# Gated cross-attention with residual, then a top-two capacity-limited mixture-of-experts feed-forward layer

A Trainium2 kernel in raw Bass, and a series of changes to it. Each change is traced through the code, then its result is given.

The kernel works through 2048 tokens in four chunks of 512 and eight head pairs per chunk. TensorE makes the transposes, queries, scores and value products, ScalarE the exponentials and most PSUM evacuations, VectorE the normalisations, row maxima and low-order bf16 remainders, and gpsimd the `pow` steps, the adds of `boB` and the indirect DMAs. While chunk `c` is attended, the queries of `c + 1` are prepared and the output projection and routing of `c - 1` are finished. Routed tokens are scattered into `rows`, where each of eight experts owns `CAP` = 538 slots, and the experts then run with weights in two slots chosen by parity, their results being scattered into `out`. Counting semaphores order everything: a producer increments on completion, and a consumer waits for a count computed from chunk, pair, expert or tile.

## The inputs

The reference program's inputs, by name, type and shape:

~~~text
x: float32 [2, 1024, 256]
ctx_1024: float32 [2, 154, 256]
mask_1x1xSxS2_ik1: int32 [1, 1, 1024, 154]
g_xattn: float32 [1]
g_ffn: float32 [1]
L0_xattn_Wq: float32 [256, 256]
L0_xattn_bq: float32 [256]
L0_xattn_Wk: float32 [256, 256]
L0_xattn_bk: float32 [256]
L0_xattn_Wv: float32 [256, 256]
L0_xattn_bv: float32 [256]
L0_xattn_Wo: float32 [256, 256]
L0_xattn_bo: float32 [256]
L0_ffn_Wg: float32 [256, 8]
L0_ffn_W1: float32 [8, 256, 1024]
L0_ffn_b1: float32 [8, 1024]
L0_ffn_W2: float32 [8, 1024, 256]
L0_ffn_b2: float32 [8, 256]
~~~

## The kernel

This version passes the check below. Parts that the changes do not touch are left out, as marked.

~~~python
from contextlib import ExitStack
import numpy as np
import concourse.bass as bass
from concourse import mybir
F32 = mybir.dt.float32
BF16 = mybir.dt.bfloat16
I32 = mybir.dt.int32
U32 = mybir.dt.uint32
ALU = mybir.AluOpType
ACT = mybir.ActivationFunctionType
AX = mybir.AxisListType
B, S, D = 2, 1024, 256
KEYS = 154
HEADS, DK = 16, 16
E, HID = 8, 1024
TOK = B * S
CAP = -(-(TOK * 2 * 105) // (E * 100))
EPS = 1e-5
BIG = float(2.0 ** 100)
P = 128
KD = D // P
PAIRS = HEADS // 2
QC = 512
NCH = TOK // QC
QT = QC // P
ROWS = 103
PK = 3 * ROWS
VW = 66
NT = TOK // P
XW = 260
SLOT = 108
ST5 = 5
LAST = CAP - 4 * SLOT
NSLOT = E * CAP
HM = HID // P
CA = 270
CB = CAP - CA
MX, SC, PVB, MISC = (0, 1), (2, 3, 4), 5, (6, 7)
H_BANK, Y_BANK, T_BANK = (0, 1, 2, 3), (4, 5), (6, 7)
# ... lines 40 to 47 left out
def post_uses(c, j):
    steps = {1: [("at", c, 0), ("at", c, 1)], 2: [("wo", c, 0), ("wo", c, 1)],
             4: [("x2t", c, 0), ("x2t", c, 1)], 5: [("lg", c)], 6: [("pos", c)]}
    if j is None:
        return [u for s in sorted(steps) for u in steps[s]]
    return steps.get(j, [])
# ... lines 54 to 61 left out
def bcast(row, n):
    return row.rearrange("(o d) -> o d", o=1).to_broadcast([n, row.shape[0]])
def hi(ap):
    v = ap.bitcast(BF16)
    n = len(v.shape)
    if n == 2:
        return v[:, 1::2]
    if n == 3:
        return v[:, :, 1::2]
    return v[:, :, :, 1::2]
def build(nc, a):
    ctx = ExitStack()
    with ctx:
        def sb(name, shape, dt):
            return ctx.enter_context(nc.sbuf_tensor(name, shape, dt))
        def sem(name):
            return ctx.enter_context(nc.semaphore(name))
        def sems(name, n):
            return [sem(f"{name}{i}") for i in range(n)]
        ps = ctx.enter_context(nc.psum_tensor("ps", [P, 8, 512], F32))
        kq = [nc.dram_tensor(n, (D, 2 * KEYS), BF16, kind="Internal").ap() for n in ("k_high", "k_low")]
        qd = [nc.dram_tensor(n, (D, TOK), BF16, kind="Internal").ap() for n in ("q_high", "q_low")]
        rows = nc.dram_tensor("expert_rows", (NSLOT + 2 * TOK, XW), F32, kind="Internal").ap()
# ... lines 85 to 88 left out
        onesb = sb("onesb", [P, P], BF16)
        small = sb("small", [P, 128], F32)
        tokid = sb("tokid", [P, NT], I32)
        dumpf = sb("dumpf", [P, 2, NT], F32)
        b1T = sb("b1T", [P, E * HM], F32)
        b1c = sb("b1c", [P, 2, HM], F32)
        b2B = sb("b2B", [P, E * D], F32)
        bvB = sb("bvB", [P, D], F32)
        boB = sb("boB", [P, D], F32)
        wgf = sb("wgf", [P, KD, E], F32)
        wg16 = sb("wg16", [P, KD, 2 * E], BF16)
        wq = sb("wq", [P, KD, D], F32)
        wk = sb("wk", [P, KD, D], F32)
        wv = sb("wv", [P, KD, D], F32)
        wo = sb("wo", [P, KD, D], F32)
        wql = sb("wql", [P, KD, D], BF16)
        wol = sb("wol", [P, KD, D], BF16)
        bq, bk = small[:, 0:2], small[:, 2:4]
        tgx, tgf = small[:, 6:7], small[:, 7:8]
# ... lines 108 to 155 left out
        posk = sb("posk", [P, 2, QT], F32)
        keep = sb("keep", [P, 2, QT], F32)
        dst = sb("dst", [P, 2, QT], F32)
        dsti = sb("dsti", [P, 2, NT], I32)
        gd = sb("gd", [P, QT], F32)
        gx = sb("gx", [P, QT], F32)
        gr = sb("gr", [P, QT], F32)
        w1 = sb("w1", [P, 2, KD, HID], F32)
        w2 = sb("w2", [P, 2, HM, D], F32)
        s_const, s_ctx, s_wqo = sem("s_const"),  sem("s_ctx"), sem("s_wqo")
        s_x = sems("s_xin", NCH)
        s_cpool = sem("s_cpool")
        s_mask = sem("s_mask")
        s_setup = sem("s_setup")
        s_zero = sem("s_zero")
        s_tanh = sem("s_tanh")
        s_dve = sem("s_dve")
        s_kh = sem("s_kh")
        s_kl = sem("s_kl")
# ... lines 175 to 206 left out
        def released(name):
            kind, c = name[0], name[1]
            k = name[2] if len(name) > 2 else 0
            return {"k": (s_kl, c + 1), "v": (s_vf, c + 1), "xt": (s_xt, KD * c + k + 1), "q": (s_ql, KD * c + k + 1),
                    "m": (s_m0, c + 1), "at": (s_att, KD * c + k + 1), "wo": (s_x2, 2 * c + k + 1),
                    "x2t": (s_x2t, KD * c + k + 1), "lg": (s_lg, c + 1), "pos": (s_pmk, c + 1)}[kind]
        def bank(name):
            return ps[:, MISC[turns[name][0]], :]
        def wait_full(eng, name):
            b, n = turns[name]
            eng.wait_ge(full[b], n + 1)
        def second_done(eng, it, par):
            u = ST5 * par + ST5 - 1
            eng.wait_ge(y_full[u % 2], it * ST5 + (u // 2 + 1))
        def before(it, par):
            return (it, 0) if par else (it - 1, 1)
        def first(it, par):
            return isinstance(it, int) and it == 0 and par == 0
        def constants(eng):
            eng.wait_ge(s_const, 16 * 5)
            eng.wait_ge(s_cpool, 16 * 5)
        block = ctx.enter_context(nc.Block())
        def view(name, base, shape, dt, at=0):
            t = base[:]
            n = len(t.shape)
            if n == 3:
                t = t.rearrange("p a b -> p (a b)")
            elif n == 4:
                t = t.rearrange("p a b c -> p (a b c)")
            t = t.bitcast(dt)
            size = int(np.prod(shape[1:]))
            assert at + size <= t.shape[1], (name, size, t.shape)
            t = t[0:shape[0], at:at + size]
            if len(shape) == 3:
                t = t.rearrange("p (a b) -> p a b", a=shape[1])
            elif len(shape) == 4:
                t = t.rearrange("p (a b c) -> p a b c", a=shape[1], b=shape[2])
            return t
# ... lines 245 to 254 left out
        def hrow(m):
            return hbuf[:, m, :] if m < 7 else hb7[:, :]
        def load_weights(q, par, e):
            q.dma_start(w1[:, par], a["W1"][bass.ds(e * D, D), :].rearrange("(k p) h -> p k h", p=P)).then_inc(s_w[par], 16)
            q.dma_start(w2[:, par], a["W2"][bass.ds(e * HID, HID), :].rearrange("(m p) d -> p m d", p=P)).then_inc(s_w[par], 16)
        @block.sync
        def _(sp):
            sp.dma_start(idf[:], a["ident"]).then_inc(s_const, 16)
            sp.dma_start(trif[:], a["before"]).then_inc(s_const, 16)
            sp.dma_start(small[:], a["small"]).then_inc(s_const, 16)
            sp.dma_start(bvB[:], bcast(a["bv"], P)).then_inc(s_const, 16)
            sp.dma_start(boB[:], bcast(a["bo"], P)).then_inc(s_const, 16)
            sp.dma_start(wk[:], a["WkT"].rearrange("(k p) n -> p k n", p=P)).then_inc(s_ctx, 16)
            sp.dma_start(ctxT[:], a["ctxT"].rearrange("(k p) b n -> p k b n", p=P)).then_inc(s_ctx, 16)
            sp.dma_start(wv[:], a["WvT"].rearrange("(k p) n -> p k n", p=P)).then_inc(s_ctx, 16)
            for c in range(NCH):
                sp.dma_start(x[:, c * QT:(c + 1) * QT, :],
                             a["x"][c * QC:(c + 1) * QC, :].rearrange("(t p) d -> p t d", p=P)).then_inc(s_x[c], 16)
                if c == 0:
                    sp.dma_start(wq[:], a["WqT"].rearrange("(k p) n -> p k n", p=P)).then_inc(s_wqo, 16)
                    sp.dma_start(mqi[:], a["mask"].rearrange("(t p) k -> p t k", p=P)).then_inc(s_mask, 16)
                    sp.dma_start(mti[0:ROWS], a["maskT"].rearrange("(t p) q -> p t q", p=ROWS)).then_inc(s_mask, 16)
                    sp.dma_start(wo[:], a["WoT"].rearrange("(k p) n -> p k n", p=P)).then_inc(s_wqo, 16)
            sp.wait_ge(s_kl, 2)
            for hl_ in range(2):
# ... lines 280 to 291 left out
            def q_bounce(c):
# ... lines 293 to 297 left out
                if c >= 2:
                    sp.wait_ge(sc_full[2], (c - 1) * PAIRS)
                for g in range(3):
                    sp.dma_start(qs[g * 32:(g + 1) * 32, c % 2],
                                 qd[1 if g == 1 else 0][:, c * QC:(c + 1) * QC].rearrange("(j r) n -> r j n", r=32)
                                 ).then_inc(s_qin, 16)
            def m_spread(c):
                sp.wait_ge(s_m0, c + 1)
                one = qs[96:128, c % 2, 0:1, :]
                sp.dma_start(qs[96:128, c % 2, 1:PAIRS, :], one.to_broadcast([32, PAIRS - 1, QC])).then_inc(s_mrep, 16)
            def x2_out(c):
                sp.wait_ge(s_x2, 2 * (c + 1))
                sp.dma_start(a["out"][c * QC:(c + 1) * QC, :].rearrange("(t p) d -> p t d", p=P),
                             x2[:]).then_inc(s_x2out, 16)
# ... lines 312 to 321 left out
            def load_rows(e, par):
                sp.dma_start(xg[:, par, 0:4, :],
                             rows[bass.ds(e * CAP, 4 * SLOT), :].rearrange("(t p) c -> p t c", p=SLOT)
                             ).then_inc(s_xg[par], 16)
                sp.dma_start(xg[0:LAST, par, 4, :], rows[bass.ds(e * CAP + 4 * SLOT, LAST), :]).then_inc(s_xg[par], 16)
            sp.wait_ge(s_disp, 16 * 2 * NT)
            for par in range(2):
                load_rows(par, par)
            def next_loads(it, par):
                e = it * 2 + par
                second_done(sp, it, par)
                load_weights(sp, par, e + 2)
                sp.wait_ge(s_add, (e + 1) * (16 * ST5))
                load_rows(e + 2, par)
            with sp.Fori(0, E // 2 - 1) as it:
                next_loads(it, 0)
                next_loads(it, 1)
            sp.wait_ge(s_add, 16 * ST5 * E)
        @block.gpsimd
        def _(pool):
            pool.dma_start(b1T[:], a["b1T"]).then_inc(s_cpool, 16)
            pool.dma_start(b2B[:], bcast(a["b2"], P)).then_inc(s_cpool, 16)
            pool.dma_start(tokid[:], a["tokid"]).then_inc(s_cpool, 16)
            pool.dma_start(dumpf[:], a["dump"]).then_inc(s_cpool, 16)
            pool.dma_start(wgf[:], a["Wg"].rearrange("(k p) e -> p k e", p=P)).then_inc(s_cpool, 16)
            pool.memset(ks[:].rearrange("p b j k -> p (b j k)").bitcast(U32), 0).then_inc(s_zero, 1)
            pool.memset(mp[:].rearrange("p a b -> p (a b)").bitcast(U32), 0).then_inc(s_zero, 1)
            pool.memset(vs[:].rearrange("p b t j v -> p (b t j v)").bitcast(U32), 0).then_inc(s_zero, 1)
            pool.memset(carry[:].bitcast(U32), 0).then_inc(s_zero, 1)
            constants(pool)
            def rsqrt(c, src, out, ready, done):
                pool.wait_ge(ready, c + 1)
                pool.tensor_tensor(out[:], src[:], half, ALU.pow).then_inc(done, 1)
            def add_bias(c):
                pool.wait_ge(s_xn, QT * (c + 1))
                if c == 0:
                    pool.wait_ge(s_setup, 1)
                for i in range(QT):
                    pool.tensor_tensor(x[:, c * QT + i, :], x[:, c * QT + i, :], boB[:], ALU.add).then_inc(s_xb, 1)
            def ids(c):
                if c >= 2:
                    pool.wait_ge(s_disp, 16 * 2 * QT * (c - 1))
                v = xs[:, c % 2, :, D:D + 1].bitcast(I32)
                pool.tensor_copy(v, tokid[:, c * QT:(c + 1) * QT].unsqueeze(2)).then_inc(s_ids, 1)
            def dispatch(c):
                pool.wait_ge(s_dst, c + 1)
                if c == 0:
                    pool.wait_ge(s_empty, 16 * E)
                pool.wait_ge(s_ids, c + 1)
                for i in range(QT):
                    for k in range(2):
                        t = c * QT + i
                        pool.indirect_dma_start(
                            out=rows, out_offset=bass.IndirectOffsetOnAxis(ap=dsti[:, k, t:t + 1].bitcast(U32), axis=0),
                            in_=xs[:, c % 2, i, :], in_offset=None).then_inc(s_disp, 16)
            rsqrt(0, ve, rstd, s_ve, s_rstd)
            pool.dma_start(a["out"][TOK:TOK + CAP, :], a["empty"][:, 0:D]).then_inc(s_dump, 16)
            for e in range(E):
                pool.dma_start(rows[e * CAP:(e + 1) * CAP, :], a["empty"]).then_inc(s_empty, 16)
            rsqrt(1, ve, rstd, s_ve, s_rstd)
            ids(0)
            ids(1)
            add_bias(0)
            add_bias(1)
            for c in range(NCH):
                if c + 2 < NCH:
                    rsqrt(c + 2, ve, rstd, s_ve, s_rstd)
                    add_bias(c + 2)
                if c >= 1:
                    rsqrt(c - 1, ve2, rstd2, s_ve2, s_rstd2)
                    dispatch(c - 1)
                    if c + 1 < NCH:
                        ids(c + 1)
            rsqrt(NCH - 1, ve2, rstd2, s_ve2, s_rstd2)
            dispatch(NCH - 1)
            pool.wait_ge(s_x2out, 16 * NCH)
            pool.wait_ge(s_dump, 16)
            for e in range(E):
                if e >= 1:
                    pool.wait_ge(s_add, e * 16 * ST5)
                for t in range(ST5):
                    n = SLOT if t < 4 else LAST
                    pool.wait_ge(s_y, e * ST5 + t + 1)
                    pool.indirect_dma_start(
                        out=a["out"], out_offset=bass.IndirectOffsetOnAxis(
# ... lines 407 to 409 left out
        def _(act):
            def q_high(c):
                for f in range(KD):
                    wait_full(act, ("q", c, f))
                    if f == 0 and c >= 1:
                        act.wait_ge(s_qout, 32 * c)
                    act.activation(qhl[:, 0, f, :], bank(("q", c, f)), ACT.Identity,
                                   bias=bq[:, f:f + 1]).then_inc(s_qh, 1)
            def turn(name, out, done, c, readers=()):
                for k in range(KD):
                    wait_full(act, (name, c, k))
                    if k == 0:
                        for s, v in readers:
                            act.wait_ge(s, v)
                    act.activation(out[:, k, :], bank((name, c, k)), ACT.Copy).then_inc(done, 1)
            def m_rows(c):
                wait_full(act, ("m", c))
                if c >= 2:
                    act.wait_ge(sc_full[2], (c - 1) * PAIRS)
                act.activation(qs[96:128, c % 2, 0, :], bank(("m", c)).bitcast(BF16)[96:128, 0:QC],
                               ACT.Copy).then_inc(s_m0, 1)
            def logits(c):
                wait_full(act, ("lg", c))
                if c >= 1:
                    act.wait_ge(s_gd, c)
                act.activation(lg16[:].rearrange("p t e -> p (t e)"), bank(("lg", c))[:, 0:QT * 2 * E],
                               ACT.Copy).then_inc(s_lg, 1)
            def gate_exp(c):
                act.wait_ge(s_gd, c + 1)
                act.activation(gx[:], gd[:], ACT.Exp).then_inc(s_gx, 1)
            def exps(c, j):
                n = c * PAIRS + j
                for t in range(3):
                    act.wait_ge(sc_full[t], n + 1)
                    if t == 0 and n >= 2:
                        act.wait_ge(pv_full, n - 1)
                    act.activation(p32[0:ROWS, n % 2, t, :], ps[0:ROWS, SC[t], :], ACT.Exp,
                                   scale=float(DK) ** -0.5).then_inc(sc_free[t], 1)
            def pv_out(c, j):
                n = c * PAIRS + j
                act.wait_ge(pv_full, n + 1)
                if j == 0 and c >= 1:
                    act.wait_ge(s_at, c)
                v = ou[:].rearrange("p (i j) v -> p i j v", i=QT)[:, :, j, :]
                act.activation(v, ps[:, PVB, 0:QT * VW].rearrange("p (i v) -> p i v", i=QT),
                               ACT.Copy).then_inc(pv_free, 1)
            def post(c, j):
                if j == 1:
                    turn("at", att, s_att, c, [(s_lg, c)] if c else ())
                if j == 4:
                    turn("x2t", x2t, s_x2t, c, [(s_x2, 2 * (c + 1))])
                if j == 5:
                    logits(c)
                if j == 6:
                    gate_exp(c)
            for par in range(2):
                load_weights(act, par, par)
            constants(act)
            act.activation(small[:, 6:8], small[:, 4:6], ACT.Tanh).then_inc(s_tanh, 1)
            for f in range(KD):
                wait_full(act, ("k", f))
                act.activation(khl[:, 0, f, :], bank(("k", f))[:, 0:2 * KEYS], ACT.Identity,
                               bias=bk[:, f:f + 1]).then_inc(s_kh, 1)
            turn("xt", xt, s_xt, 0)
            q_high(0)
            m_rows(0)
            for c in range(NCH):
                for j in range(PAIRS):
                    exps(c, j)
                    if c + 1 < NCH:
                        if j == 0:
                            turn("xt", xt, s_xt, c + 1, [(s_ql, 2 * (c + 1))])
                        if j == 1:
                            q_high(c + 1)
                    if c >= 1:
                        post(c - 1, j)
                    if j == 7 and c + 1 < NCH:
                        m_rows(c + 1)
                    if j >= 1:
# ... lines 489 to 492 left out
            def t_parts(it, par, k):
                u = 3 * par + k
                return u % 2, it * 3 + u // 2
# ... lines 496 to 508 left out
            def gelus(it, par):
# ... lines 510 to 512 left out
                for m in range(HM):
                    for ch in range(2):
# ... lines 515 to 519 left out
                        act.activation(hrow(m)[:, w], ps[:, H_BANK[b], 0:(CA if ch == 0 else CB)],
                                       ACT.Gelu_apprx_tanh, bias=b1c[:, par, m:m + 1]).then_inc(h_free[b], 1)
            def expert(it, par, last=False):
                gelus(it, par)
                if not last:
                    if par == 0:
                        turn_rows(it, 1)
                    else:
                        turn_rows(it + 1, 0)
# ... lines 529 to 537 left out
        def _(dve):
            own = [0]
            def link(ins):
                own[0] += 1
                ins.then_inc(s_dve, 1)
                dve.wait_ge(s_dve, own[0])
            def mark(ins):
                own[0] += 1
                ins.then_inc(s_dve, 1)
            def settle():
                dve.wait_ge(s_dve, own[0])
            def lown(eng_out, full_):
                return dve.tensor_tensor(eng_out, full_, hi(full_), ALU.subtract)
            def norm(c, src, st, mvt, vet, rs, out, s_v_, s_r, s_out):
# ... lines 552 to 556 left out
                settle()
                dve.tensor_scalar(vet[:].unsqueeze(2), mvt[:, :, 1:2], EPS, None, ALU.add).then_inc(s_v_, 1)
                dve.wait_ge(s_r, c + 1)
                for i in range(QT):
                    dve.tensor_scalar(out(i), src(i), mvt[:, i, 0:1], rs[:, i:i + 1], ALU.subtract,
                                      ALU.mult).then_inc(s_out, 1)
            def norm_x(c):
                dve.wait_ge(s_x[c], 16)
                if c >= 1:
                    dve.wait_ge(full[turns[("xt", c - 1, 1)][0]], turns[("xt", c - 1, 1)][1] + 1)
                norm(c, lambda i: x[:, c * QT + i, :], st6, mv, ve, rstd, lambda i: xn[:, i, :], s_ve, s_rstd, s_xn)
            def low_xt(c):
                dve.wait_ge(s_xt, 2 * (c + 1))
                lown(xtl[:], xt[:]).then_inc(s_xtl, 1)
            def q_low(c):
                for f in range(KD):
                    dve.wait_ge(s_qh, 2 * c + f + 1)
                    dve.scalar_tensor_tensor(out=qhl[:, 1, f, :], in0=bank(("q", c, f)), scalar=bq[:, f:f + 1],
                                             in1=qhl[:, 0, f, :], op0=ALU.add, op1=ALU.subtract).then_inc(s_ql, 1)
            def maxes(c, js):
                for j in js:
                    for i in range(QT):
# ... lines 579 to 583 left out
            def m_halves(c):
# ... lines 585 to 588 left out
                else:
                    dve.wait_ge(s_m0, c)
                link(dve.tensor_copy(mp[:, :, 96:112], nm[:]))
                dve.tensor_tensor(mp[:, :, 112:128], nm[:], mp[:, :, 96:112], ALU.subtract).then_inc(s_mp, 1)
            def lows(c, j):
                n = c * PAIRS + j
                for t in range(3):
                    dve.wait_ge(sc_free[t], n + 1)
                lown(pl[:, n % 2], p32[0:ROWS, n % 2]).then_inc(s_pl, 1)
            def attend(c):
                dve.wait_ge(pv_free, (c + 1) * PAIRS)
                if c >= 1:
                    dve.wait_ge(full[turns[("at", c - 1, 1)][0]], turns[("at", c - 1, 1)][1] + 1)
# ... lines 602 to 608 left out
            def low_att(c):
                dve.wait_ge(s_att, 2 * (c + 1))
                lown(atl[:], att[:]).then_inc(s_atl, 1)
# ... lines 612 to 623 left out
            def norm_x2(c):
                dve.wait_ge(s_x2, 2 * (c + 1))
                if c >= 2:
                    dve.wait_ge(s_disp, 16 * 2 * QT * (c - 1))
                norm(c, lambda i: x2[:, i, :], st62, mv2, ve2, rstd2, lambda i: xs[:, c % 2, i, 0:D],
                     s_ve2, s_rstd2, s_xs)
            def low_x2(c):
                dve.wait_ge(s_x2t, 2 * (c + 1))
                lown(x2l[:], x2t[:]).then_inc(s_x2l, 1)
# ... lines 633 to 677 left out
            def post(c, j):
                if j == 0:
                    attend(c)
                if j == 1:
                    low_att(c)
                if j == 2:
                    residual(c)
                    norm_x2(c)
                if j == 4:
                    low_x2(c)
                if j == 5:
                    choose(c)
                if j == 6:
                    place(c)
# ... lines 692 to 696 left out
            dve.tensor_scalar(boB[:], boB[:], tgx, None, ALU.mult).then_inc(s_setup, 1)
            settle()
            for f in range(KD):
                dve.wait_ge(s_kh, f + 1)
                dve.scalar_tensor_tensor(out=khl[:, 1, f, :], in0=bank(("k", f))[:, 0:2 * KEYS], scalar=bk[:, f:f + 1],
                                         in1=khl[:, 0, f, :], op0=ALU.add, op1=ALU.subtract).then_inc(s_kl, 1)
            norm_x(0)
            dve.wait_ge(s_zero, 3)
            for i in range(6):
                b, t = i // 3, i % 3
                settle()
                wait_full(dve, ("v", i))
                dve.tensor_tensor(vf[:], bank(("v", i))[0:ROWS, 0:D], bvB[0:ROWS, :],
                                  ALU.add).then_inc(s_vf, 1)
                dve.wait_ge(s_vf, i + 1)
                for h in range(2):
                    mine = small[0:ROWS, 16 + 3 * h + t:17 + 3 * h + t]
                    v = vf[:].rearrange("p (j h d) -> p j h d", h=2, d=DK)[:, :, h, :]
                    o = vs[:, b, t, :, 32 * h:32 * h + 32].rearrange("p j (l d) -> p j l d", l=2)
                    link(dve.tensor_scalar(o[:, :, 0, :], v, mine, None, ALU.mult))
                    mark(dve.scalar_tensor_tensor(out=o[:, :, 1, :], in0=v, scalar=mine, in1=o[:, :, 0, :],
                                                  op0=ALU.mult, op1=ALU.subtract))
                    dve.tensor_copy(vs[:, b, t, :, 64 + h], mine.to_broadcast([ROWS, PAIRS])).then_inc(s_v, 1)
            dve.wait_ge(s_wqo, 32)
            mark(lown(wql[:], wq[:]))
            mark(lown(wol[:], wo[:]))
# ... lines 723 to 749 left out
            for j in range(PAIRS):
                post(NCH - 1, j)
            def weight_part(par, g):
                k, h = g // 4, (g % 4) * (HID // 4)
                lown(w1l[:, par, k, h:h + HID // 4], w1[:, par, k, h:h + HID // 4]).then_inc(s_wl, 1)
                lown(w2l[:, par, g, :], w2[:, par, g, :]).then_inc(s_wl, 1)
            def low_rows(it, par):
                e = it * 2 + par
                for k in range(3):
                    u = 3 * par + k
                    dve.wait_ge(t_free[u % 2], it * 3 + (u // 2 + 1))
                lown(xgl[:], xgt[:]).then_inc(s_xgl, 1)
            def low_hidden(it, par, m):
                e = it * 2 + par
                for ch in range(2):
                    dve.wait_ge(h_free[(2 * m + ch) % 4], e * 4 + (m // 2 + 1))
                lown(hl[:, m, :], hrow(m)).then_inc(s_hl, 1)
            def row_weights(it, par):
                e = it * 2 + par
                dve.wait_ge(s_xg[par], it * 32 + 32)
                if not (isinstance(e, int) and e == 0):
                    dve.wait_ge(s_y, e * ST5)
                for n, t0, t1 in ((SLOT, 0, 4), (LAST, 4, 5)):
                    dve.tensor_tensor(wt[0:n, t0:t1], xg[0:n, par, t0:t1, D + 3],
                                      rank[0:n, bass.ds(e, 1)].to_broadcast([n, t1 - t0]), ALU.is_equal).then_inc(s_wt, 1)
                dve.wait_ge(s_wt, e * 6 + 2)
                for n, t0, t1 in ((SLOT, 0, 4), (LAST, 4, 5)):
                    dve.tensor_tensor(wt[0:n, t0:t1], wt[0:n, t0:t1], xg[0:n, par, t0:t1, D + 2],
                                      ALU.mult).then_inc(s_wt, 1)
                dve.wait_ge(s_wt, e * 6 + 4)
                for n, t0, t1 in ((SLOT, 0, 4), (LAST, 4, 5)):
                    dve.tensor_tensor(wt[0:n, t0:t1], wt[0:n, t0:t1], xg[0:n, par, t0:t1, D + 1],
                                      ALU.add).then_inc(s_wt, 1)
                dve.wait_ge(s_wt, e * 6 + 6)
            def outputs(it, par):
                e = it * 2 + par
                for t in range(ST5):
                    n = SLOT if t < 4 else LAST
                    u = ST5 * par + t
                    dve.wait_ge(y_full[u % 2], it * 5 + (u // 2 + 1))
                    if t == 0 and not (isinstance(e, int) and e == 0):
                        dve.wait_ge(s_add, e * (16 * ST5))
                    dve.tensor_tensor(yb[0:n, t, :], ps[0:n, Y_BANK[u % 2], 0:D], b2B[0:n, bass.ds(e * D, D)],
                                      ALU.add).then_inc(y_free[u % 2], 1)
                    dve.wait_ge(y_free[u % 2], it * 5 + (u // 2 + 1))
                    dve.tensor_scalar(yb[0:n, t, :], yb[0:n, t, :], wt[0:n, t:t + 1], None, ALU.mult).then_inc(s_y, 1)
            def expert(it, par, last=False):
                if not last:
                    o = 1 - par
                    dve.wait_ge(s_w[o], (it + par) * 32 + 32)
                    if not first(it, par):
                        second_done(dve, *before(it, par))
                for m in range(HM):
                    low_hidden(it, par, m)
                    if not last:
                        weight_part(1 - par, m)
                row_weights(it, par)
                if not last:
                    low_rows(it + par, 1 - par)
                outputs(it, par)
            dve.wait_ge(s_w[0], 32)
            for g in range(8):
                weight_part(0, g)
            low_rows(0, 0)
            expert(0, 0)
            expert(0, 1)
            with dve.Fori(1, E // 2 - 1) as it:
                expert(it, 0)
                expert(it, 1)
            expert(E // 2 - 1, 0)
            expert(E // 2 - 1, 1, last=True)
        @block.tensor
        def _(pe):
            def begin(name):
                if last_use[name]:
                    pe.wait_ge(*released(last_use[name]))
                return bank(name)
            def finish(name, mm):
                mm.then_inc(full[turns[name][0]], 1)
            def transposes(name, c, src):
                for k in range(KD):
# ... lines 831 to 834 left out
            def product3(out, lhs, rhs, parts):
                n = 0
                for k in range(parts):
                    lh, ll = lhs(k)
                    rh, rl = rhs(k)
                    for l, r in ((lh, rh), (lh, rl), (ll, rh)):
                        mm = pe.matmul(out, l, r, start=(n == 0), stop=(n == 3 * parts - 1))
                        n += 1
                return mm
            def queries(c):
                pe.wait_ge(s_xtl, c + 1)
                for f in range(KD):
                    o = begin(("q", c, f))
                    w = slice(f * P, (f + 1) * P)
                    mm = product3(o, lambda k: (hi(wq[:, k, w]), wql[:, k, w]),
                                  lambda k: (hi(xt[:, k, :]), xtl[:, k, :]), KD)
                    finish(("q", c, f), mm)
            def score_rows(c, js):
                b = c // (NCH // B)
                for j in js:
                    for i in range(QT):
                        n = (c * PAIRS + j) * QT + i
                        if n >= 2:
                            pe.wait_ge(mx_free[n % 2], n // 2)
                        o = ps[:, MX[n % 2], 0:2 * KEYS]
                        qt = (c * QT + i) % (S // P)
                        pe.matmul(o.rearrange("p (h k) -> p h k", h=2), idb[:],
                                  mq[:, qt:qt + 1, :].to_broadcast([P, 2, KEYS]), start=True, stop=False)
                        pe.matmul(o, qs[0:96, c % 2, j, i * P:(i + 1) * P], ks[0:96, b, j, 0:2 * KEYS],
                                  start=False, stop=True).then_inc(mx_full[n % 2], 1)
            def shift_rows(c):
                pe.wait_ge(s_mp, c + 1)
                o = begin(("m", c)).bitcast(BF16)
                for i in range(QT):
                    mm = pe.transpose(o[:, i * P:(i + 1) * P], mp[:, i, :], idb[:])
                finish(("m", c), mm)
            def scores(c, j):
                n = c * PAIRS + j
                b = c // (NCH // B)
                q0 = (c * QC) % S
                for t in range(3):
                    if n >= 1:
                        pe.wait_ge(sc_free[t], n)
                    o = ps[0:ROWS, SC[t], :]
                    pe.matmul(o, idb[0:ROWS, 0:ROWS], mt[:, t, q0:q0 + QC], start=True, stop=False)
                    pe.matmul(o, ks[:, b, j, t * ROWS:(t + 1) * ROWS], qs[:, c % 2, j, :],
                              start=False, stop=True).then_inc(sc_full[t], 1)
            def values(c, j):
                n = c * PAIRS + j
                b = c // (NCH // B)
                pe.wait_ge(s_pl, n + 1)
                if n >= 1:
                    pe.wait_ge(pv_free, n)
                for i in range(QT):
                    q = slice(i * P, (i + 1) * P)
                    for t in range(3):
                        v = vs[:, b, t, j, :]
                        o = ps[:, PVB, i * VW:(i + 1) * VW]
                        pe.matmul(o, hi(p32[0:ROWS, n % 2, t, q]), v, start=(t == 0), stop=False)
                        mm = pe.matmul(o, pl[:, n % 2, t, q], v, start=False, stop=(t == 2))
                mm.then_inc(pv_full, 1)
            def post(c, j):
                if j == 1:
                    pe.wait_ge(s_at, c + 1)
                    v = at[:].rearrange("p (i j) h d -> p i (j h d)", i=QT)
                    transposes("at", c, lambda i, k: v[:, i, k * P:(k + 1) * P])
                if j == 2:
                    pe.wait_ge(s_atl, c + 1)
                    for g in range(2):
                        o = begin(("wo", c, g))
                        for u in range(2):
                            q = slice((2 * g + u) * P, (2 * g + u + 1) * P)
                            mm = product3(o[:, u * D:(u + 1) * D], lambda k: (hi(att[:, k, q]), atl[:, k, q]),
                                          lambda k: (hi(wo[:, k, :]), wol[:, k, :]), KD)
                        finish(("wo", c, g), mm)
                if j == 4:
                    pe.wait_ge(s_xs, QT * (c + 1))
                    transposes("x2t", c, lambda i, k: xs[:, c % 2, i, k * P:(k + 1) * P])
                if j == 5:
                    pe.wait_ge(s_x2l, c + 1)
                    o = begin(("lg", c))
                    for i in range(QT):
                        q = slice(i * P, (i + 1) * P)
                        for k in range(KD):
                            pe.matmul(o[:, i * 16:(i + 1) * 16], hi(x2t[:, k, q]), wg16[:, k, :],
                                      start=(k == 0), stop=False)
                            mm = pe.matmul(o[:, i * 16:(i + 1) * 16], x2l[:, k, q], wg16[:, k, :],
                                           start=False, stop=(k == KD - 1))
                    finish(("lg", c), mm)
                if j == 6:
                    pe.wait_ge(s_m12, c + 1)
                    o = begin(("pos", c))[:, 0:QT * E]
                    pe.matmul(o, trib[:], msum[:].rearrange("p t e -> p (t e)"), start=True, stop=False)
                    mm = pe.matmul(o, onesb[:], mcum[:].rearrange("p t e -> p (t e)"), start=False, stop=True)
                    finish(("pos", c), mm)
            pe.wait_ge(s_ctx, 48)
            for f in range(KD):
                o = begin(("k", f))[:, 0:2 * KEYS].rearrange("p (b k) -> p b k", b=B)
# ... lines 933 to 950 left out
            for c in range(NCH):
                pe.wait_ge(s_mrep, 16 * (c + 1))
                for j in range(PAIRS):
                    scores(c, j)
                    if c + 1 < NCH:
                        if j == 0:
                            pe.wait_ge(s_xn, QT * (c + 2))
                            transposes("xt", c + 1, lambda i, k: xn[:, i, k * P:(k + 1) * P])
                        if j == 1:
                            queries(c + 1)
                        if j == 3:
                            pe.wait_ge(s_qin, 48 * (c + 2))
                        if 3 <= j <= 6:
                            score_rows(c + 1, (2 * j - 6, 2 * j - 5))
                        if j == 7:
                            shift_rows(c + 1)
                    if c >= 1:
                        post(c - 1, j)
                    if c == 0 and j == 1:
                        pe.wait_ge(s_v, 12)
                    if j >= 1:
                        values(c, j - 1)
                values(c, PAIRS - 1)
            for j in range(PAIRS):
                post(NCH - 1, j)
            def turn_rows(it, par):
                pe.wait_ge(s_xg[par], it * 32 + 32)
                for k in range(3):
                    u = 3 * par + k
                    b = u % 2
                    if not (isinstance(it, int) and it == 0 and u < 2):
                        pe.wait_ge(t_free[b], it * 3 + u // 2)
                    if k < 2:
# ... lines 984 to 986 left out
                    else:
                        for kk in range(KD):
                            mm = pe.transpose(ps[:, T_BANK[b], kk * LAST:(kk + 1) * LAST],
                                              xg[0:LAST, par, 4, kk * P:(kk + 1) * P], idf[0:LAST, 0:LAST])
                    mm.then_inc(t_full[b], 1)
            def hidden(it, par):
                e = it * 2 + par
# ... lines 994 to 1011 left out
            def second(it, par):
                e = it * 2 + par
                pe.wait_ge(s_hl, e * HM + HM)
                for t in range(ST5):
# ... lines 1016 to 1022 left out
                    for m in range(HM):
# ... lines 1024 to 1027 left out
                        mm = pe.matmul(o, hlo, wh, start=False, stop=(m == HM - 1))
                    mm.then_inc(y_full[b], 1)
            turn_rows(0, 0)
            def expert(it, par, last=False):
                hidden(it, par)
                if not last:
                    turn_rows(it + par, 1 - par)
                second(it, par)
            expert(0, 0)
            expert(0, 1)
            with pe.Fori(1, E // 2 - 1) as it:
                expert(it, 0)
                expert(it, 1)
            expert(E // 2 - 1, 0)
            expert(E // 2 - 1, 1, last=True)
_OUT = (TOK + CAP, D)
def kernel(x, ctx_1024, mask_1x1xSxS2_ik1, g_xattn, g_ffn, L0_xattn_Wq, L0_xattn_bq, L0_xattn_Wk, L0_xattn_bk,
           L0_xattn_Wv, L0_xattn_bv, L0_xattn_Wo, L0_xattn_bo, L0_ffn_Wg, L0_ffn_W1, L0_ffn_b1, L0_ffn_W2, L0_ffn_b2):
    import concourse.bacc as bacc
    from concourse.bass_utils import run_bass_kernel_spmd
    f = np.float32
    ctxT = np.transpose(np.asarray(ctx_1024), (2, 0, 1))
    mask = np.asarray(mask_1x1xSxS2_ik1).reshape(S, KEYS)
    maskT = mask.T
    small = np.zeros((P, 128), f)
    small[:, 0:2] = np.asarray(L0_xattn_bq).reshape(KD, P).T
    small[:, 2:4] = np.asarray(L0_xattn_bk).reshape(KD, P).T
    small[:, 4] = np.asarray(g_xattn)[0]
    small[:, 5] = np.asarray(g_ffn)[0]
    small[:, 8:16] = np.arange(E, 0, -1)
    r = np.arange(P)[:, None] + ROWS * np.arange(3)[None, :]
    small[:, 16:19] = r < KEYS
    small[:, 19:22] = (r >= KEYS) & (r < 2 * KEYS)
    small[:, 24:28] = -0.5
    sel = np.zeros((2, HEADS, PAIRS, PK), np.uint16)
    for h in range(HEADS):
        sel[:, h, h // 2, (h % 2) * KEYS:(h % 2 + 1) * KEYS] = 0x3F80
    tok = np.arange(NT)[None, :] * P + np.arange(P)[:, None]
    empty = np.zeros((CAP, XW), f)
    empty[:, D] = (TOK + np.arange(CAP)).astype(np.int32).view(f)
    arrays = {
        "x": np.asarray(x).reshape(TOK, D),
        "ctxT": np.concatenate([ctxT, ctxT, ctxT[:, :, 0:PK - 2 * KEYS]], axis=2),
        "mask": mask,
        "maskT": np.concatenate([maskT, maskT, maskT[0:PK - 2 * KEYS]], axis=0),
        "WqT": np.asarray(L0_xattn_Wq).T, "WkT": np.asarray(L0_xattn_Wk).T,
        "WvT": np.asarray(L0_xattn_Wv).T, "WoT": np.asarray(L0_xattn_Wo).T,
        "bv": np.asarray(L0_xattn_bv), "bo": np.asarray(L0_xattn_bo),
        "Wg": np.asarray(L0_ffn_Wg),
        "W1": np.asarray(L0_ffn_W1).reshape(E * D, HID),
        "W2": np.asarray(L0_ffn_W2).reshape(E * HID, D),
        "b1T": np.asarray(L0_ffn_b1).reshape(E * HM, P).T,
        "b2": np.asarray(L0_ffn_b2).reshape(E * D),
        "small": small,
        "ident": np.eye(P, dtype=f),
        "before": np.triu(np.ones((P, P), f), 1),
        "shift_sel": sel.reshape(2 * HEADS, PAIRS, PK),
        "tokid": tok.astype(np.int32),
        "dump": np.stack([NSLOT + 2 * tok, NSLOT + 2 * tok + 1], axis=1).astype(f),
        "empty": empty,
    }
    arrays = {k: np.ascontiguousarray(v) for k, v in arrays.items()}
    nc = bacc.Bacc("TRN2", target_bir_lowering=False, num_devices=1)
    aps = {k: nc.dram_tensor("in_" + k, v.shape, mybir.dt.from_np(v.dtype), kind="ExternalInput").ap()
           for k, v in arrays.items()}
    aps["out"] = nc.dram_tensor("out_y", _OUT, F32, kind="ExternalOutput").ap()
    build(nc, aps)
    r = run_bass_kernel_spmd(nc, [{"in_" + k: v for k, v in arrays.items()}], core_ids=[0])
    return r.results[0]["out_y"][0:TOK].reshape(B, S, D)
~~~

## The check

Each version is built for the chip and then run in the instruction-level simulator with its race detector on. The run must end, and the outputs must be finite and agree with the reference within bounds. A version can fail by a data race (a PSUM bank conflict among them), a semaphore race, a deadlock, NaN or inf, wrong values, a read of memory that it has not written, or a refusal by the build. The simulator fills memory that was never written with NaN and refuses most reads of bytes that still belong to an earlier tile.

## Change 1, to the kernel above

~~~diff
--- before.py
+++ after.py
@@ -95,6 +95,7 @@
         b2B = sb("b2B", [P, E * D], F32)
         bvB = sb("bvB", [P, D], F32)
         boB = sb("boB", [P, D], F32)
+        empty = sb("empty", [P, XW], F32)
         wgf = sb("wgf", [P, KD, E], F32)
         wg16 = sb("wg16", [P, KD, 2 * E], BF16)
         wq = sb("wq", [P, KD, D], F32)
@@ -224,7 +225,7 @@
             return isinstance(it, int) and it == 0 and par == 0
         def constants(eng):
             eng.wait_ge(s_const, 16 * 5)
-            eng.wait_ge(s_cpool, 16 * 5)
+            eng.wait_ge(s_cpool, 16 * 6)
         block = ctx.enter_context(nc.Block())
         def view(name, base, shape, dt, at=0):
             t = base[:]
@@ -343,6 +344,7 @@
             pool.dma_start(b2B[:], bcast(a["b2"], P)).then_inc(s_cpool, 16)
             pool.dma_start(tokid[:], a["tokid"]).then_inc(s_cpool, 16)
             pool.dma_start(dumpf[:], a["dump"]).then_inc(s_cpool, 16)
+            pool.dma_start(empty[:], a["empty"]).then_inc(s_cpool, 16)
             pool.dma_start(wgf[:], a["Wg"].rearrange("(k p) e -> p k e", p=P)).then_inc(s_cpool, 16)
             pool.memset(ks[:].rearrange("p b j k -> p (b j k)").bitcast(U32), 0).then_inc(s_zero, 1)
             pool.memset(mp[:].rearrange("p a b -> p (a b)").bitcast(U32), 0).then_inc(s_zero, 1)
@@ -366,7 +368,7 @@
             def dispatch(c):
                 pool.wait_ge(s_dst, c + 1)
                 if c == 0:
-                    pool.wait_ge(s_empty, 16 * E)
+                    pool.wait_ge(s_empty, 16 * 2 * E)
                 pool.wait_ge(s_ids, c + 1)
                 for i in range(QT):
                     for k in range(2):
@@ -375,20 +377,23 @@
                             out=rows, out_offset=bass.IndirectOffsetOnAxis(ap=dsti[:, k, t:t + 1].bitcast(U32), axis=0),
                             in_=xs[:, c % 2, i, :], in_offset=None).then_inc(s_disp, 16)
             rsqrt(0, ve, rstd, s_ve, s_rstd)
-            pool.dma_start(a["out"][TOK:TOK + CAP, :], a["empty"][:, 0:D]).then_inc(s_dump, 16)
+            pool.dma_start(a["out"][TOK:TOK + SLOT, :], empty[0:SLOT, 0:D]).then_inc(s_dump, 16)
             for e in range(E):
-                pool.dma_start(rows[e * CAP:(e + 1) * CAP, :], a["empty"]).then_inc(s_empty, 16)
+                d = rows[e * CAP:e * CAP + 4 * SLOT, :].rearrange("(t p) c -> p t c", p=SLOT)
+                pool.dma_start(d, empty[0:SLOT, :].unsqueeze(1).to_broadcast([SLOT, 4, XW])).then_inc(s_empty, 16)
+                pool.dma_start(rows[e * CAP + 4 * SLOT:(e + 1) * CAP, :], empty[0:LAST, :]).then_inc(s_empty, 16)
             rsqrt(1, ve, rstd, s_ve, s_rstd)
             ids(0)
             ids(1)
             add_bias(0)
             add_bias(1)
             for c in range(NCH):
+                if c >= 1:
+                    rsqrt(c - 1, ve2, rstd2, s_ve2, s_rstd2)
                 if c + 2 < NCH:
                     rsqrt(c + 2, ve, rstd, s_ve, s_rstd)
                     add_bias(c + 2)
                 if c >= 1:
-                    rsqrt(c - 1, ve2, rstd2, s_ve2, s_rstd2)
                     dispatch(c - 1)
                     if c + 1 < NCH:
                         ids(c + 1)
@@ -704,7 +709,6 @@
             dve.wait_ge(s_zero, 3)
             for i in range(6):
                 b, t = i // 3, i % 3
-                settle()
                 wait_full(dve, ("v", i))
                 dve.tensor_tensor(vf[:], bank(("v", i))[0:ROWS, 0:D], bvB[0:ROWS, :],
                                   ALU.add).then_inc(s_vf, 1)
@@ -1040,7 +1044,7 @@
                 expert(it, 1)
             expert(E // 2 - 1, 0)
             expert(E // 2 - 1, 1, last=True)
-_OUT = (TOK + CAP, D)
+_OUT = (TOK + SLOT, D)
 def kernel(x, ctx_1024, mask_1x1xSxS2_ik1, g_xattn, g_ffn, L0_xattn_Wq, L0_xattn_bq, L0_xattn_Wk, L0_xattn_bk,
            L0_xattn_Wv, L0_xattn_bv, L0_xattn_Wo, L0_xattn_bo, L0_ffn_Wg, L0_ffn_W1, L0_ffn_b1, L0_ffn_W2, L0_ffn_b2):
     import concourse.bacc as bacc
@@ -1063,8 +1067,8 @@
     for h in range(HEADS):
         sel[:, h, h // 2, (h % 2) * KEYS:(h % 2 + 1) * KEYS] = 0x3F80
     tok = np.arange(NT)[None, :] * P + np.arange(P)[:, None]
-    empty = np.zeros((CAP, XW), f)
-    empty[:, D] = (TOK + np.arange(CAP)).astype(np.int32).view(f)
+    empty = np.zeros((P, XW), f)
+    empty[:, D] = (TOK + np.arange(P)).astype(np.int32).view(f)
     arrays = {
         "x": np.asarray(x).reshape(TOK, D),
         "ctxT": np.concatenate([ctxT, ctxT, ctxT[:, :, 0:PK - 2 * KEYS]], axis=2),
~~~

The change stages `empty` in SBUF and fills `rows` from it, shrinks the dump area of `out` to `SLOT` rows, moves the `ve2` `rsqrt` ahead of the `ve` one, and drops a `settle()` before `vf` is written. Two things are to be checked: whether gpsimd's new `rsqrt` order matches the order in which VectorE posts `s_ve` and `s_ve2`, and whether each `vf` write follows all earlier reads of `vf`.

In the kernel above gpsimd runs `rsqrt(3, ve, ...)` and `add_bias(3)`, which waits for 16 `s_xn`, ahead of `rsqrt(0, ve2, ...)`. `norm_x2(0)` waits for that last call, so VectorE must issue `norm_x(3)` first, or that kernel could not end. Now gpsimd at `c = 1` waits for `s_ve2` before it gives `norm_x(3)` its fourth `s_rstd`: a closed circle, but in chunk 1. The free-slot ids that the new `empty` repeats between tiles matter only in the expert loop, later still.

The six `vf` rounds come before both, since TensorE waits for `s_v` at 12 in chunk 0. Within a round, `link` at `h = 1` waits for an `s_dve` count that covers the `h = 0` reads. The `h = 1` `scalar_tensor_tensor` reads `vf` under `mark`, which increments without waiting, and the `tensor_copy` behind it carries no wait.

The next round passes only `wait_full(dve, ("v", i))`, a TensorE count, and then writes `vf`. The Trainium skill's VectorE page lets an op that is not held start before the pipe empties, so queue order is no fence, and the write is unordered against that read.

Verdict: it fails with a data race.

Result: the version failed with a data race.

~~~text
RaceCondition: Single-core race (core 0)
WRITE(vf) without proper synchronization with prior op READ(vf) which is DVE instruction #25, but this WRITE is only synchronized with DVE instructions through #24.
Prior Instruction I-1344 : DVE TensorScalarPtr wait:S[s_dve]>=14 out=[dt.bfloat16@vs_set+48:[[3168, 103], [66, 8], [1, 16]]] in=[dt.float32@vf_set+16:[[256, 103], [32, 8], [1, 16]], dt.float32@small_set+19:[[128, 103], [1, 1]], dt.bfloat16@vs_set+32:[[3168, 103], [66, 8], [1, 16]]] op0=AluOpType.mult reverse0=False op1=AluOpType.subtract reverse1=False apply_transpose=False is_tensor_scalar_addr=False is_scalar_tensor_tensor=True is_tensor_tensor_scan=False negate_second_output=False  update:S[s_dve]++1
[cut]
~~~

## Change 2, to the kernel above

This one passes the check and is taken as given; a later change starts from it.

~~~diff
--- before.py
+++ after.py
@@ -849,10 +849,10 @@
                     mm = product3(o, lambda k: (hi(wq[:, k, w]), wql[:, k, w]),
                                   lambda k: (hi(xt[:, k, :]), xtl[:, k, :]), KD)
                     finish(("q", c, f), mm)
-            def score_rows(c, js):
+            def score_rows(c, js, tiles=range(QT)):
                 b = c // (NCH // B)
                 for j in js:
-                    for i in range(QT):
+                    for i in tiles:
                         n = (c * PAIRS + j) * QT + i
                         if n >= 2:
                             pe.wait_ge(mx_free[n % 2], n // 2)
@@ -879,13 +879,14 @@
                     pe.matmul(o, idb[0:ROWS, 0:ROWS], mt[:, t, q0:q0 + QC], start=True, stop=False)
                     pe.matmul(o, ks[:, b, j, t * ROWS:(t + 1) * ROWS], qs[:, c % 2, j, :],
                               start=False, stop=True).then_inc(sc_full[t], 1)
-            def values(c, j):
+            def values(c, j, tiles=range(QT)):
                 n = c * PAIRS + j
                 b = c // (NCH // B)
-                pe.wait_ge(s_pl, n + 1)
-                if n >= 1:
-                    pe.wait_ge(pv_free, n)
-                for i in range(QT):
+                if tiles[0] == 0:
+                    pe.wait_ge(s_pl, n + 1)
+                    if n >= 1:
+                        pe.wait_ge(pv_free, n)
+                for i in tiles:
                     q = slice(i * P, (i + 1) * P)
                     for t in range(3):
                         v = vs[:, b, t, j, :]
~~~

## Change 3, on top of change 2

~~~diff
--- before.py
+++ after.py
@@ -162,7 +162,7 @@
         gr = sb("gr", [P, QT], F32)
         w1 = sb("w1", [P, 2, KD, HID], F32)
         w2 = sb("w2", [P, 2, HM, D], F32)
-        s_const, s_ctx, s_wqo = sem("s_const"),  sem("s_ctx"), sem("s_wqo")
+        s_const, s_ctx, s_wqo = sem("s_const"), sem("s_ctx"), sem("s_wqo")
         s_x = sems("s_xin", NCH)
         s_cpool = sem("s_cpool")
         s_mask = sem("s_mask")
@@ -375,14 +375,15 @@
                             out=rows, out_offset=bass.IndirectOffsetOnAxis(ap=dsti[:, k, t:t + 1].bitcast(U32), axis=0),
                             in_=xs[:, c % 2, i, :], in_offset=None).then_inc(s_disp, 16)
             rsqrt(0, ve, rstd, s_ve, s_rstd)
-            pool.dma_start(a["out"][TOK:TOK + CAP, :], a["empty"][:, 0:D]).then_inc(s_dump, 16)
-            for e in range(E):
-                pool.dma_start(rows[e * CAP:(e + 1) * CAP, :], a["empty"]).then_inc(s_empty, 16)
             rsqrt(1, ve, rstd, s_ve, s_rstd)
             ids(0)
             ids(1)
             add_bias(0)
             add_bias(1)
+            pool.wait_ge(s_m0, 1)
+            pool.dma_start(a["out"][TOK:TOK + CAP, :], a["empty"][:, 0:D]).then_inc(s_dump, 16)
+            for e in range(E):
+                pool.dma_start(rows[e * CAP:(e + 1) * CAP, :], a["empty"]).then_inc(s_empty, 16)
             for c in range(NCH):
                 if c + 2 < NCH:
                     rsqrt(c + 2, ve, rstd, s_ve, s_rstd)
@@ -462,8 +463,6 @@
                     logits(c)
                 if j == 6:
                     gate_exp(c)
-            for par in range(2):
-                load_weights(act, par, par)
             constants(act)
             act.activation(small[:, 6:8], small[:, 4:6], ACT.Tanh).then_inc(s_tanh, 1)
             for f in range(KD):
@@ -473,6 +472,8 @@
             turn("xt", xt, s_xt, 0)
             q_high(0)
             m_rows(0)
+            for par in range(2):
+                load_weights(act, par, par)
             for c in range(NCH):
                 for j in range(PAIRS):
                     exps(c, j)
@@ -781,9 +782,12 @@
                     dve.tensor_tensor(wt[0:n, t0:t1], wt[0:n, t0:t1], xg[0:n, par, t0:t1, D + 1],
                                       ALU.add).then_inc(s_wt, 1)
                 dve.wait_ge(s_wt, e * 6 + 6)
-            def outputs(it, par):
+            def outputs(it, par, last):
                 e = it * 2 + par
                 for t in range(ST5):
+                    if t < 4 and not last:
+                        weight_part(1 - par, 2 * t)
+                        weight_part(1 - par, 2 * t + 1)
                     n = SLOT if t < 4 else LAST
                     u = ST5 * par + t
                     dve.wait_ge(y_full[u % 2], it * 5 + (u // 2 + 1))
@@ -801,12 +805,10 @@
                         second_done(dve, *before(it, par))
                 for m in range(HM):
                     low_hidden(it, par, m)
-                    if not last:
-                        weight_part(1 - par, m)
                 row_weights(it, par)
                 if not last:
                     low_rows(it + par, 1 - par)
-                outputs(it, par)
+                outputs(it, par, last)
             dve.wait_ge(s_w[0], 32)
             for g in range(8):
                 weight_part(0, g)
@@ -893,7 +895,8 @@
                         o = ps[:, PVB, i * VW:(i + 1) * VW]
                         pe.matmul(o, hi(p32[0:ROWS, n % 2, t, q]), v, start=(t == 0), stop=False)
                         mm = pe.matmul(o, pl[:, n % 2, t, q], v, start=False, stop=(t == 2))
-                mm.then_inc(pv_full, 1)
+                if tiles[-1] == QT - 1:
+                    mm.then_inc(pv_full, 1)
             def post(c, j):
                 if j == 1:
                     pe.wait_ge(s_at, c + 1)
~~~

The change delays the `empty` fills behind `s_m0` and the first `load_weights` behind `m_rows(0)`, moves `weight_part` from the hidden loop into `outputs`, and increments `pv_full` only after the last tile. Two things are to be checked: whether `m_rows(0)` can finish without gpsimd work queued behind the `s_m0` wait, and whether `w1l` and `w2l` are rewritten only after their last reads and in the order `s_wl` counts.

Ahead of `pool.wait_ge(s_m0, 1)` gpsimd has issued the memsets, `rsqrt(0)`, `rsqrt(1)` and both first `add_bias` calls. Next behind it for VectorE is `rsqrt(2)`, for `norm_x(2)`. That call waits for the chunk 1 `xt` transposes, which TensorE issues after `s_mrep`, and `m_spread(0)` raises `s_mrep` only after `s_m0`. In the version it starts from, `norm_x(2)` thus already had to follow the shift work, so of the `s_rstd` counts `m_rows(0)` needs only those given earlier. gpsimd itself awaits `s_empty` and `s_dump`, and `s_w[0]` is first awaited after every `post`.

`weight_part(1 - par, g)` rewrites the slot of the preceding expert. `second_done(dve, *before(it, par))` at the head of `expert` waits for that expert's last `y_full`. Matmuls complete in program order by the Trainium skill's TensorE page, so its `hidden` and `second` reads are over.

In `outputs`, `t` = 0 to 3 issues `g` = 0 to 7 in order, two increments each, 16 per expert as before. TensorE's `second` for the current expert precedes the next `hidden`, so no circle forms. Every call keeps the default tiles, ending at `QT - 1`, so `pv_full` rises once per pair.

Verdict: it passes the check.

Result: the version passed the check.

## Change 4, to the kernel above

~~~diff
--- before.py
+++ after.py
@@ -95,6 +95,7 @@
         b2B = sb("b2B", [P, E * D], F32)
         bvB = sb("bvB", [P, D], F32)
         boB = sb("boB", [P, D], F32)
+        empty = sb("empty", [P, XW], F32)
         wgf = sb("wgf", [P, KD, E], F32)
         wg16 = sb("wg16", [P, KD, 2 * E], BF16)
         wq = sb("wq", [P, KD, D], F32)
@@ -224,7 +225,7 @@
             return isinstance(it, int) and it == 0 and par == 0
         def constants(eng):
             eng.wait_ge(s_const, 16 * 5)
-            eng.wait_ge(s_cpool, 16 * 5)
+            eng.wait_ge(s_cpool, 16 * 6)
         block = ctx.enter_context(nc.Block())
         def view(name, base, shape, dt, at=0):
             t = base[:]
@@ -343,6 +344,7 @@
             pool.dma_start(b2B[:], bcast(a["b2"], P)).then_inc(s_cpool, 16)
             pool.dma_start(tokid[:], a["tokid"]).then_inc(s_cpool, 16)
             pool.dma_start(dumpf[:], a["dump"]).then_inc(s_cpool, 16)
+            pool.dma_start(empty[:], a["empty"]).then_inc(s_cpool, 16)
             pool.dma_start(wgf[:], a["Wg"].rearrange("(k p) e -> p k e", p=P)).then_inc(s_cpool, 16)
             pool.memset(ks[:].rearrange("p b j k -> p (b j k)").bitcast(U32), 0).then_inc(s_zero, 1)
             pool.memset(mp[:].rearrange("p a b -> p (a b)").bitcast(U32), 0).then_inc(s_zero, 1)
@@ -366,7 +368,7 @@
             def dispatch(c):
                 pool.wait_ge(s_dst, c + 1)
                 if c == 0:
-                    pool.wait_ge(s_empty, 16 * E)
+                    pool.wait_ge(s_empty, 16 * 2 * E)
                 pool.wait_ge(s_ids, c + 1)
                 for i in range(QT):
                     for k in range(2):
@@ -375,9 +377,11 @@
                             out=rows, out_offset=bass.IndirectOffsetOnAxis(ap=dsti[:, k, t:t + 1].bitcast(U32), axis=0),
                             in_=xs[:, c % 2, i, :], in_offset=None).then_inc(s_disp, 16)
             rsqrt(0, ve, rstd, s_ve, s_rstd)
-            pool.dma_start(a["out"][TOK:TOK + CAP, :], a["empty"][:, 0:D]).then_inc(s_dump, 16)
+            pool.dma_start(a["out"][TOK:TOK + SLOT, :], empty[0:SLOT, 0:D]).then_inc(s_dump, 16)
             for e in range(E):
-                pool.dma_start(rows[e * CAP:(e + 1) * CAP, :], a["empty"]).then_inc(s_empty, 16)
+                d = rows[e * CAP:e * CAP + 4 * SLOT, :].rearrange("(t p) c -> p t c", p=SLOT)
+                pool.dma_start(d, empty[0:SLOT, :].unsqueeze(1).to_broadcast([SLOT, 4, XW])).then_inc(s_empty, 16)
+                pool.dma_start(rows[e * CAP + 4 * SLOT:(e + 1) * CAP, :], empty[0:LAST, :]).then_inc(s_empty, 16)
             rsqrt(1, ve, rstd, s_ve, s_rstd)
             ids(0)
             ids(1)
@@ -1040,7 +1044,7 @@
                 expert(it, 1)
             expert(E // 2 - 1, 0)
             expert(E // 2 - 1, 1, last=True)
-_OUT = (TOK + CAP, D)
+_OUT = (TOK + SLOT, D)
 def kernel(x, ctx_1024, mask_1x1xSxS2_ik1, g_xattn, g_ffn, L0_xattn_Wq, L0_xattn_bq, L0_xattn_Wk, L0_xattn_bk,
            L0_xattn_Wv, L0_xattn_bv, L0_xattn_Wo, L0_xattn_bo, L0_ffn_Wg, L0_ffn_W1, L0_ffn_b1, L0_ffn_W2, L0_ffn_b2):
     import concourse.bacc as bacc
@@ -1063,8 +1067,8 @@
     for h in range(HEADS):
         sel[:, h, h // 2, (h % 2) * KEYS:(h % 2 + 1) * KEYS] = 0x3F80
     tok = np.arange(NT)[None, :] * P + np.arange(P)[:, None]
-    empty = np.zeros((CAP, XW), f)
-    empty[:, D] = (TOK + np.arange(CAP)).astype(np.int32).view(f)
+    empty = np.zeros((P, XW), f)
+    empty[:, D] = (TOK + np.arange(P)).astype(np.int32).view(f)
     arrays = {
         "x": np.asarray(x).reshape(TOK, D),
         "ctxT": np.concatenate([ctxT, ctxT, ctxT[:, :, 0:PK - 2 * KEYS]], axis=2),
~~~

The change loads `P` rows of `empty` into SBUF, fills each expert's block of `rows` from there with two DMAs, and cuts the dump area of `out` to `SLOT` rows. Two things are to be checked: whether scatters into `out` that may be in flight together never address the same row, and whether the fills counted by `s_empty` cover all `CAP` rows with ids inside `out`.

Before each of an expert's five scatters gpsimd waits for `s_y`, which VectorE raises when a tile of `yb` is ready. There `s_add` is awaited once per expert from `e = 1` on, for `e * 16 * ST5`, so it covers only earlier experts. The five may be in flight together. In the kernel above a free slot carries `TOK` plus its slot number, 538 distinct rows. Now slot `t * 108 + p` carries `TOK + p`, so 538 slots share 108 ids.

`dispatch` overwrites only the slots that tokens take, and routing sets their number. An expert with 429 tokens or fewer leaves at least 109 free slots, so two of them name one row. Ids differ within a tile, so the two lie in different scatters. The Trainium skill's DMA page orders two DMAs only by a waited semaphore, so their accesses to that row of `out` race. The host keeps `[0:TOK]`, so on a chip only discarded rows would suffer; the check's race rule is what is broken.

The fills hold: 4 × 108 + 106 = 538 rows, 16 DMAs for `16 * 2 * E`, and ids below `TOK + SLOT`.

Verdict: it fails with a data race.

Result: the version failed with a data race.

~~~text
RaceCondition: Single-core race (core 0)
READ(out_y) without proper synchronization with prior op WRITE(out_y) that updates s_add to 64, but this READ only waited on s_add >= 0. Both are SDMA packets (numbered per (queue, engine) ring, over the whole run, in the order their producers registered them): prior is packet #58 on SWDGE queue 0 (qPoolDynamic) engine 12; current is packet #59 on SWDGE queue 0 (qPoolDynamic) engine 1: different SDMA engines of one queue, and nothing but a waited semaphore orders packets across engines. Remedy: wait the earlier DMA's semaphore before issuing the later one, or keep every packet of one destinati [cut]
[cut]
~~~
